# A change to a kernel

A Trainium2 kernel in raw Bass. Each change is traced through the code before it is run; then its result is given, and at the end why.

## The inputs

From the reference program:

~~~python
kernel_name = 'mk_xattn_ffn_d2_seqx_r4_4afe63'
~~~

The reference program's inputs, by name, type and shape:

~~~text
x: float32 [16, 128, 512]
ctx_1024: float32 [16, 128, 256]
fside_BxSx2_0: float32 [16, 128, 2]
L0_xattn_Wq: float32 [512, 2048]
L0_xattn_Wk: float32 [256, 2048]
L0_xattn_Wv: float32 [256, 2048]
L0_xattn_Wo: float32 [2048, 512]
L0_xattn_gq: float32 [128]
L0_xattn_gk: float32 [128]
L0_ffn_W1: float32 [1024, 512]
L0_ffn_b1: float32 [1024]
L0_ffn_W2: float32 [1024, 1024]
L0_ffn_b2: float32 [1024]
L0_ffn_W3: float32 [512, 1024]
L0_ffn_b3: float32 [512]
L1_xattn_Wq: float32 [512, 512]
L1_xattn_Wkv: float32 [256, 1024]
L1_xattn_Wout: float32 [512, 512]
L1_xattn_bout: float32 [512]
L1_ffn_W_q: float32 [512, 128]
L1_ffn_keys: float32 [2, 64, 64]
L1_ffn_down_embed: float32 [1024, 512]
L1_ffn_up_embed: float32 [1024, 512]
L1_ffn_gate_w: float32 [512, 2048]
L1_ffn_up_w: float32 [512, 2048]
L1_ffn_down_w: float32 [2048, 512]
~~~

## The kernel

This version passes the check below. Parts that the changes do not touch are left out, as marked.

~~~python
from contextlib import ExitStack
import concourse.bass as bass
from concourse import mybir
ALU = mybir.AluOpType
ACT = mybir.ActivationFunctionType
AX = mybir.AxisListType
F32 = mybir.dt.float32
F32R = mybir.dt.float32r
I32 = mybir.dt.int32
U32 = mybir.dt.uint32
P = 128
T = 2048
NB = 16
DM = 512
KD = DM // P
CD = 256
KC = CD // P
# ... lines 18 to 20 left out
AHEAD_FROM = 24
# ... lines 22 to 31 left out
def product(pe, out, pairs, first=True, last=True):
    terms = [t for a, b in pairs for t in part_products(a, b)]
    for n, (st, mv) in enumerate(terms):
        mm = pe.matmul(out, st, mv, start=first and n == 0, stop=last and n == len(terms) - 1)
    return mm
# ... lines 37 to 55 left out
def l0_attention(place, sem, bank, ident, ident_in, x, ctxT, wq, wk, wv, wo, gq, gk, x1):
    H, D, HALF, G = 16, 128, 8, 4
    W = HALF * D
    STEPS = 2 * NB
# ... lines 60 to 71 left out
    wqp = [parts(f"wq{g}", [P, KD, G * D]) for g in range(2)]
    wkp = [parts(f"wk{g}", [P, KC, G * D]) for g in range(2)]
    wvp = [parts(f"wv{g}", [P, KC, G * D]) for g in range(2)]
    wop = [parts(f"wo{g}", [P, G, DM]) for g in range(2)]
# ... lines 76 to 82 left out
    q_sb = [sb(f"q_sb{g}", [P, G * D], F32) for g in range(2)]
    k_sb = [sb(f"k_sb{g}", [P, G * D], F32) for g in range(2)]
    v_sb = [sb(f"v_sb{g}", [P, G * D], F32) for g in range(2)]
    qT_sb = [sb(f"qT_sb{g}", [P, G * P], F32) for g in range(2)]
    kT_sb = [sb(f"kT_sb{g}", [P, G * P], F32) for g in range(2)]
    junk = [sb(f"junk{g}", [P, 2 * G, P], mybir.dt.bfloat16) for g in range(2)]
    prob = [sb(f"prob{g}", [P, G, P], F32) for g in range(2)]
    pT_sb = [sb(f"pT_sb{g}", [P, G * P], F32) for g in range(2)]
    oTp = [parts(f"oT{g}", [P, G, P]) for g in range(2)]
# ... lines 92 to 97 left out
    ssq = [sb(f"ssq{g}", [P, 2, G], F32) for g in range(2)]
    rms = [sb(f"rms{g}", [P, 3, 2 * G], F32) for g in range(2)]
    constants = sb("constants", [P, 3, 2 * G], F32)
    mx = [sb(f"mx{g}", [P, 2, G], F32) for g in range(2)]
    den = [sb(f"den{g}", [P, 2, G], F32) for g in range(2)]
    names = """ident_loaded x_loaded ctx_loaded xres_loaded0 xres_loaded1 xres_loaded2 xres_loaded3 xres_loaded4 xres_loaded5
        g_loaded stats_ready ln_eps ln_ready xn_ready xT_turned xT_hi xT_lo ctx_hi ctx_split set eps_added0 eps_added1 stored
        s_turn y_begun y_ready y_added wq0_staged wv_staged wk_staged wq1_staged wo0_staged wo1_staged""".split()
    names += [f"{n}{g}" for g in range(2) for n in """q_made k_made v_made q_copied v_copied q_squared k_squared
# ... lines 107 to 110 left out
    S = {n: sem("a_" + n) for n in names}
    def at(n, s):
        return S[n], s + 1
    def there(s):
        return not isinstance(s, int) or 0 <= s < STEPS
# ... lines 116 to 128 left out
    def staged(n, h):
        raw = LANDS[h][load_of(n)]
        g = int(n[2])
        if load_of(n) != n:
            return raw.rearrange("p (k w) -> p k w", k=KC)[:, :, g * G * D:(g + 1) * G * D]
# ... lines 134 to 148 left out
    FIRST, LOOP0, END0, LOOP1, END1, LAST = -1, 3, NB - 2, NB + 2, AHEAD_FROM, STEPS + 1
# ... lines 150 to 160 left out
    def sync(sp, ahead):
# ... lines 162 to 165 left out
        def load_x(s):
            row = sp.snap((s - NB) * P)
            if not (isinstance(s, int) and s == NB):
                sp.wait_ge(*at("xn_ready", s - 1))
            sp.dma_start(x_in[:], x[bass.ds(row, P), :]).then_inc(S["x_loaded"], 16)
# ... lines 171 to 175 left out
        def store(s):
            row, col = sp.snap((s - NB) * P), sp.snap((s - NB) * DM)
            sp.wait_ge(S["y_added"], s + 1)
            sp.dma_start(x1[bass.ds(row, P), :], xres[:].rearrange("p b d -> p (b d)")[:, bass.ds(col, DM)]).then_inc(S["stored"], 16)
        def step(s, second_half=True, storing=True):
# ... lines 181 to 189 left out
            if second_half and there(s + 2):
                load_x(s + 2)
            if now == STEPS - 1:
# ... lines 193 to 195 left out
            if now is not None and AHEAD_FROM <= now < STEPS - 1:
# ... lines 197 to 213 left out
    def gpsimd(pool, ahead):
        def fetch(n, h, after=()):
            q, k, v, o = (w[h].rearrange("(k p) w -> p k w", p=P) for w in (wq, wk, wv, wo))
            src = {"wq0": q[:, :, 0:G * D], "wq1": q[:, :, G * D:W], "wv": v, "wk": k, "wo0": o[:, 0:G], "wo1": o[:, G:2 * G]}[n]
# ... lines 218 to 230 left out
        def root(s):
            pool.wait_ge(*at("stats_ready", s))
            pool.tensor_tensor(ln_t[:], mv[:, 1:2], constants[:, 2, 0:1], ALU.add).then_inc(S["ln_eps"], 1)
            pool.wait_ge(*at("ln_eps", s))
            pool.tensor_tensor(mv[:, 1:2], ln_t[:], constants[:, 1, 0:1], ALU.pow).then_inc(S["ln_ready"], 1)
        def step(s, roots=False):
            now = s if isinstance(s, int) else None
            if now == FIRST:
                for n in ("wq0", "wk", "wq1", "wv", "wo0", "wo1"):
                    fetch(n, 0)
                for i, value in enumerate((D * EPS, -0.5, EPS)):
                    pool.memset(constants[:, i, :], value).then_inc(S["set"], 1)
                pool.wait_ge(S["set"], 3)
                root(0)
                split_ctx(0)
                root(1)
            if there(s):
                means(s, 0)
            if now is not None and AHEAD_FROM < now < STEPS:
                ahead["gpsimd"](pool, now)
            if now == NB - 1:
                split_lo(pool, "wq0", 1)
                fetch("wq1", 1, after=[("wq0", 2)])
# ... lines 254 to 261 stand in the diff
                root(s + 2)
            if now == 0:
                fetch("wq0", 1, after=[("wq0", 1)])
                fetch("wv", 1, after=[("wk0", 1), ("wk1", 1)])
                fetch("wk", 1, after=[("wv0", 1), ("wv1", 1)])
            if now == NB - 1:
                fetch("wo0", 1, after=[("wk0", 2), ("wk1", 2)])
                fetch("wo1", 1, after=[("wq1", 2)])
        all_steps(pool, step, roots=True)
    def tensor(pe, ahead):
        def turn(out_bank, src, what):
            for j in range(4):
                t = pe.transpose(bank[out_bank][:, j * P:(j + 1) * P], src[:, j * P:(j + 1) * P], ident[:])
            t.then_inc(S[what], 1)
        def turn_x(s):
            if isinstance(s, int) and s == 0:
                pe.wait_ge(S["ident_loaded"], 16)
            pe.wait_ge(*at("xn_ready", s))
            turn(2, xn, "xT_turned")
        def queries(s, g):
            if g == 0:
                pe.wait_ge(*at("xT_lo", s))
            new_weights(pe, s, f"wq{g}")
            pairs = [((xTp[0][:, k, :], xTp[1][:, k, :]), (wqp[g][0][:, k, :], wqp[g][1][:, k, :])) for k in range(KD)]
            product(pe, bank[(7, 3)[g]][:], pairs).then_inc(S[f"q_made{g}"], 1)
        def keys(s, g):
            if isinstance(s, int) and s == 0 and g == 0:
# ... lines 289 to 295 stand in the diff
                if isinstance(s, int) and s == 1:
                    pe.wait_ge(*at("v_copied0", 0))
            else:
                pe.wait_ge(*at("q_copied1", s))
            new_weights(pe, s, f"wv{g}")
            pairs = [((ctxp[0][:, k, :], ctxp[1][:, k, :]), (wvp[g][0][:, k, :], wvp[g][1][:, k, :])) for k in range(KC)]
            product(pe, bank[(6, 3)[g]][:], pairs).then_inc(S[f"v_made{g}"], 1)
        def turn_q(s, g):
            if g == 0:
                pe.wait_ge(*at("q_copied0", s))
            elif there(s - 1):
                pe.wait_ge(*at("y_added", s - 1))
            turn((1, 0)[g], q_sb[g], f"q_turned{g}")
        def turn_k(s, g):
# ... lines 310 to 315 left out
        def score(s, g):
# ... lines 317 to 319 left out
            for j in range(G):
# ... lines 321 to 328 left out
        def mix(s, g):
            pe.wait_ge(*at(f"pT_copied{g}", s))
            if g == 1 and there(s + 1):
                pe.wait_ge(*at("v_copied0", s + 1))
            for j in range(G):
                c = slice(j * P, (j + 1) * P)
                mm = pe.matmul(bank[(0, 6)[g]][:, c], v_sb[g][:, c], pT_sb[g][:, c], start=True, stop=True)
            mm.then_inc(S[f"mixed{g}"], 1)
        def output(s, g):
            pe.wait_ge(*at(f"oT_lo{g}", s))
            new_weights(pe, s, f"wo{g}")
            pairs = [((oTp[g][0][:, j, :], oTp[g][1][:, j, :]), (wop[g][0][:, j, :], wop[g][1][:, j, :])) for j in range(G)]
            mm = product(pe, bank[0][:], pairs, first=g == 0, last=g == 1)
            mm.then_inc(S[("y_begun", "y_ready")[g]], 1)
        def step(s):
            now = s if isinstance(s, int) else None
            if there(s):
# ... lines 346 to 382 stand in the diff
            if there(s + 1) and not (isinstance(s, int) and s == FIRST):
                values(s + 1, 0)
            if there(s):
                turn_p(s, 0)
# ... lines 387 to 396 stand in the diff
            act.wait_ge(*at("xT_turned", s))
            if there(s - 1):
                act.wait_ge(*at("q_made1", s - 1))
            act.activation(flat(xTp[0]), bank[2][:], ACT.Copy).then_inc(S["xT_hi"], 1)
        def split_ctx(s):
            act.wait_ge(S["ctx_loaded"], 16 * (s + 1))
            if there(s - 1):
                act.wait_ge(*at("v_made1", s - 1))
            act.activation(ctxp[0][:], ctx_in[:], ACT.Copy).then_inc(S["ctx_hi"], 1)
        def square_q(s, g):
            act.wait_ge(*at(f"q_copied{g}", s))
            for j in range(G):
                a = act.activation(junk[g][:, j, :], q_sb[g][:, j * D:(j + 1) * D], ACT.Square, accum_out=ssq[g][:, 0, j:j + 1])
            a.then_inc(S[f"q_squared{g}"], 1)
# ... lines 411 to 417 stand in the diff
            act.wait_ge(*at(f"v_made{g}", s))
            act.activation(v_sb[g][:], bank[(6, 3)[g]][:], ACT.Copy).then_inc(S[f"v_copied{g}"], 1)
        def copy_qT(s, g):
            act.wait_ge(*at(f"q_turned{g}", s))
            act.activation(qT_sb[g][:], bank[(1, 0)[g]][:], ACT.Copy).then_inc(S[f"qT_copied{g}"], 1)
        def exps(s, g):
            act.wait_ge(*at(f"bias_ready{g}", s))
            for j in range(G):
                a = act.activation(prob[g][:, j, :], bank[(1, 3)[g]][:, j * P:(j + 1) * P], ACT.Exp,
                                   bias=mx[g][:, 1, j:j + 1], scale=rms[g][:, 0, j:j + 1],
                                   accum_out=den[g][:, 0, j:j + 1])
            a.then_inc(S[f"exped{g}"], 1)
        def split_o(s, g):
            act.wait_ge(*at(f"mixed{g}", s))
            act.activation(flat(oTp[g][0]), bank[(0, 6)[g]][:], ACT.Copy).then_inc(S[f"oT_hi{g}"], 1)
        def step(s):
            now = s if isinstance(s, int) else None
            if there(s - 1):
                split_o(s - 1, 0)
            if there(s) and now != 0:
# ... lines 438 to 447 stand in the diff
            if now is not None and AHEAD_FROM < now <= AHEAD_FROM + 4:
                ahead["split_hi"](act, now - AHEAD_FROM - 1)
            if now == NB - 1:
                split_hi(act, "wq0", 1)
            if now == NB:
# ... lines 453 to 464 stand in the diff
            if now == FIRST:
                split_ctx(0)
                split_hi(act, "wq0", 0)
            if there(s + 1):
                split_xT(s + 1)
            if now == FIRST:
                for n in ("wk0", "wk1", "wq1", "wv0", "wv1"):
                    split_hi(act, n, 0)
            if there(s):
                square_q(s, 1)
            if now == NB - 1:
                split_hi(act, "wk0", 1)
# ... lines 477 to 492 stand in the diff
            if now in (0, NB):
# ... lines 494 to 501 stand in the diff
        chain = [0]
        def then(ins):
            chain[0] = chain[0] + 1
            ins.then_inc(S["s_turn"], 1)
            dve.wait_ge(S["s_turn"], chain[0])
        def statistics(s):
            if isinstance(s, int):
                for i in {0: (0,), 1: (1,), 2: (2,), 4: (3, 4, 5)}.get(s, ()):
                    dve.wait_ge(S[f"xres_loaded{i}"], 16)
            if isinstance(s, int) and s == 1:
                dve.wait_ge(*at("xn_ready", 0))
            then(dve.bn_stats(bn[:], xres[:].rearrange("p b d -> p (b d)")[:, bass.ds(s * DM, DM)]))
            dve.bn_aggr(mv[:], bn[:]).then_inc(S["stats_ready"], 1)
        def layer_norm(s, first_half):
# ... lines 516 to 519 left out
                dve.wait_ge(*at("ln_ready", s))
                dve.tensor_copy(kept, mv[:])
                dve.tensor_scalar(xn[:], xres[:].rearrange("p b d -> p (b d)")[:, bass.ds(s * DM, DM)], mv[:, 0:1], mv[:, 1:2],
                                  ALU.subtract, ALU.mult).then_inc(S["xn_ready"], 1)
            else:
                dve.wait_ge(S["x_loaded"], 16 * (s - NB + 1))
                then(dve.tensor_copy(ln_now[:], kept))
                dve.tensor_scalar(xn[:], x_in[:], ln_now[:, 0:1], ln_now[:, 1:2], ALU.subtract, ALU.mult
                                  ).then_inc(S["xn_ready"], 1)
        def split_xT(s):
            dve.wait_ge(*at("xT_hi", s))
            dve.tensor_tensor(flat(xTp[1]), bank[2][:], flat(xTp[0]), ALU.subtract).then_inc(S["xT_lo"], 1)
        def copy_q(s, g):
            dve.wait_ge(*at(f"q_made{g}", s))
            dve.tensor_copy(q_sb[g][:], bank[(7, 3)[g]][:]).then_inc(S[f"q_copied{g}"], 1)
# ... lines 535 to 541 stand in the diff
            dve.wait_ge(*at(f"k_turned{g}", s))
            dve.tensor_scalar(kT_sb[g][:], bank[(6, 1)[g]][:], gqk[:, 2:3], None, ALU.mult).then_inc(S[f"kT_copied{g}"], 1)
        def maxima(s, g):
            dve.wait_ge(*at(f"scored{g}", s))
            then(dve.tensor_reduce(mx[g][:, 0, :], bank[(1, 3)[g]][:].rearrange("p (h k) -> p h k", h=G),
                                   AX.X, ALU.max))
            dve.scalar_tensor_tensor(mx[g][:, 1, :], mx[g][:, 0, :], -1.0, rms[g][:, 0, 0:G], ALU.mult, ALU.mult
                                     ).then_inc(S[f"bias_ready{g}"], 1)
        def normalise(s, g):
            dve.wait_ge(*at(f"exped{g}", s))
            then(dve.reciprocal(den[g][:, 1, :], den[g][:, 0, :]))
            dve.tensor_tensor(prob[g][:], prob[g][:], den[g][:, 1, :].unsqueeze(2).to_broadcast([P, G, P]),
                              ALU.mult).then_inc(S[f"normed{g}"], 1)
        def copy_pT(s, g):
            dve.wait_ge(*at(f"p_turned{g}", s))
# ... lines 557 to 563 left out
            dve.tensor_tensor(r, r, bank[0][:], ALU.add).then_inc(S["y_added"], 1)
        def step(s, first_half=False):
            now = s if isinstance(s, int) else None
            dve.sem_clear(S["s_turn"])
            chain[0] = 0
            if there(s - 1):
                maxima(s - 1, 1)
            if now == FIRST:
                statistics(0)
            if there(s + 1):
                layer_norm(s + 1, first_half or now == NB - 2)
            if now == FIRST:
                statistics(1)
            if now == 0:
                split_lo(dve, "wv0", 0)
# ... lines 579 to 584 stand in the diff
                split_lo(dve, "wo1", 1)
# ... lines 586 to 618 stand in the diff
                split_xT(s + 1)
            if now == FIRST:
                for n in ("wk0", "wk1", "wq1"):
                    split_lo(dve, n, 0)
            if there(s):
                copy_kT(s, 0)
            if there(s - 1):
                add_y(s - 1)
# ... lines 627 to 633 stand in the diff
            if now in (0, NB):
                split_lo(dve, "wo0", now // NB)
# ... lines 636 to 646 stand in the diff
            if there(s):
                copy_kT(s, 1)
# ... lines 649 to 656 stand in the diff
    HID = 1024
    KH = HID // P
    CH = 512
# ... lines 660 to 666 stand in the diff
                      + " relu0 2 relu1 2 h21_lo 2 b12 .0625 bn .03125 mv .03125 root .03125 constants .03125")
    def sb(name, shape, dtype):
        return place("f_" + name, shape, dtype, spots[name])
    def parts(name, shape):
        return sb(name + "_hi", shape, F32R), sb(name + "_lo", shape, F32R)
    w1p = parts("w1", [P, KD, HID])
    w2p = [parts(f"w2{n}", [P, KH, P]) for n in range(KH)]
    w3p = [parts(f"w3{n}", [P, 2, DM]) for n in range(KH // 2)]
    stage = [sb(f"stage{i}", [P, PIECE], F32) for i in range(2)]
    x_in = [sb(f"x_in{i}", [P, DM], F32) for i in range(2)]
    res = [sb(f"res{i}", [P, DM], F32) for i in range(2)]
    xTp = parts("xT", [P, KD, CH])
    h1p = parts("h1", [P, KH, CH])
    h2p = [parts(f"h2{i}", [P, CH]) for i in range(2)]
    relu = [sb(f"relu{i}", [P, CH], F32) for i in range(2)]
    b12 = sb("b12", [P, 2, KH], F32)
# ... lines 683 to 685 left out
    rooted = sb("root", [P, 2], F32)
# ... lines 687 to 690 left out
    S = {n: sem("f_" + n) for n in names}
    def tile_of(c, j):
        return TPC * c + j + 1
    def hid(c, layer, m):
        return 2 * KH * c + layer * KH + m + 1
# ... lines 696 to 719 left out
    def split_hi(act, i):
        act.wait_ge(S[f"w_first{i}" if i < 2 else f"w_staged{i % 2}"], 16 * max(1, i // 2))
        if ORDER[i] in FREE:
            act.wait_ge(A[FREE[ORDER[i]]], 2 * NB)
        act.activation(home(i, 0), raw(i), ACT.Copy).then_inc(S["w_hi"], 1)
    def split_lo(pool, i):
        pool.wait_ge(S["w_hi"], i + 1)
        pool.tensor_tensor(home(i, 1), raw(i), home(i, 0), ALU.subtract).then_inc(S["w_cut"], 1)
    def load_x(sp, c, j):
        row = sp.snap((c * TPC + j) * P)
        if not (isinstance(c, int) and c == 0 and j < 2):
            sp.wait_ge(S["xT_turned"], tile_of(c, j) - 2)
        sp.dma_start(x_in[j % 2][:], x1[bass.ds(row, P), :]).then_inc(S[f"x_loaded{j % 2}"], 16)
    def kept_in(j, last):
        return x_in[j % 2] if last and j >= 2 else res[j % 2]
    def kept_there(c, j, last):
        if last and j >= 2:
            return S[f"x_loaded{j % 2}"], 16 * (2 * NC + 1)
        return S[f"res_loaded{j % 2}"], 16 * (2 * c + j // 2 + 1)
    def loads_ahead(sp, s):
        if s == AHEAD_FROM:
# ... lines 741 to 754 stand in the diff
            row = sp.snap((c * TPC + j) * P)
            if last and j >= 2:
                sp.wait_ge(S["xT_turned"], tile_of(c, j))
            elif not (first and j < 2):
                sp.wait_ge(S[f"stored{j % 2}"], 16 * (2 * c + j // 2))
            there, _ = kept_there(c, j, last)
            sp.dma_start(kept_in(j, last)[:], x1[bass.ds(row, P), :]).then_inc(there, 16)
        def store(c, j, last=False):
            row = sp.snap((c * TPC + j) * P)
            sp.wait_ge(S["y_added"], tile_of(c, j))
            sp.dma_start(x2[bass.ds(row, P), :], kept_in(j, last)[:]).then_inc(S[f"stored{j % 2}"], 16)
        def step(c, first=False):
            load_res(c, 0, first)
            load_res(c, 1, first)
            for j in range(TPC):
                load_x(sp, c + 1, j)
# ... lines 771 to 774 left out
        sp.wait_ge(A["stored"], 16 * NB)
        sp.dma_start(b3r[:], b3).then_inc(S["b3_loaded"], 16)
        step(0, first=True)
# ... lines 778 to 784 left out
        for j in range(TPC):
            store(NC - 1, j, last=True)
        for i in range(2):
            sp.wait_ge(S[f"stored{i}"], 16 * 2 * NC)
    def root(pool, c, j):
        pool.wait_ge(S["stats_ready"], tile_of(c, j))
        pool.tensor_tensor(rooted[:, j % 2:j % 2 + 1], mv[:, j % 2, 1:2], constants[:, 0:1], ALU.add).then_inc(S["eps_added"], 1)
        pool.wait_ge(S["eps_added"], tile_of(c, j))
        pool.tensor_tensor(mv[:, j % 2, 1:2], rooted[:, j % 2:j % 2 + 1], constants[:, 1:2], ALU.pow).then_inc(S["ln_ready"], 1)
    def gpsimd_ahead(pool, s):
        if s == AHEAD_FROM + 1:
            pool.memset(constants[:, 0:1], EPS).then_inc(S["set"], 1)
            pool.memset(constants[:, 1:2], -0.5).then_inc(S["set"], 1)
        if s <= AHEAD_FROM + 4:
# ... lines 799 to 810 stand in the diff
            pool.tensor_tensor(kept_in(j, last)[:], kept_in(j, last)[:], b3r[:], ALU.add).then_inc(S["bias_added"], 1)
        def step(c, first=False, last=False):
            if not first:
                add_bias(c - 1, 2)
                add_bias(c - 1, 3)
            add_bias(c, 0, last)
            add_bias(c, 1, last)
            if not last and not first:
                for j in range(TPC):
                    root(pool, c + 1, j)
        for i in range(4, len(ORDER)):
            if i in (9, 13):
                root(pool, 1, (i - 9) // 2)
                root(pool, 1, (i - 9) // 2 + 1)
# ... lines 825 to 828 left out
        step(0, first=True)
# ... lines 830 to 835 left out
    def turn_x(pe, c, j):
# ... lines 837 to 842 left out
    def hidden1(pe, c, m):
        first = isinstance(c, int) and c == 0
# ... lines 845 to 851 left out
        pairs = [((w1p[0][:, k, cols], w1p[1][:, k, cols]), (xTp[0][:, k, :], xTp[1][:, k, :])) for k in range(KD)]
        product(pe, bank[HB[m % 2]][:], pairs).then_inc(S["h_made"], 1)
    def tensor(pe, ahead):
        def hidden2(c, m, first):
# ... lines 856 to 858 left out
            for k in range(KH):
# ... lines 860 to 862 left out
                mm = product(pe, bank[HB[m % 2]][:], [pair], first=k == 0, last=k == KH - 1)
            mm.then_inc(S["h_made"], 1)
        def output(c, m, first):
# ... lines 866 to 868 left out
            if m == 0 and first:
                pe.wait_ge(A["y_added"], 2 * NB)
            elif m == 0:
                pe.wait_ge(S["y_added"], tile_of(c, 0) - 1)
            for j in range(TPC):
                rows = slice(j * P, (j + 1) * P)
                mm = product(pe, bank[j][:], [((h2p[m % 2][0][:, rows], h2p[m % 2][1][:, rows]),
                                               (w3p[m // 2][0][:, m % 2, :], w3p[m // 2][1][:, m % 2, :]))], first=m == 0, last=m == KH - 1)
            mm.then_inc(S["y_made"], 1)
        def step(c, first=False, last=False):
            for m in range(BEGUN if first else 0, KH):
                hidden1(pe, c, m)
            for m in range(KH):
# ... lines 882 to 884 left out
                if not last and m in (2, 6):
                    turn_x(pe, c + 1, m // 2 - 1)
                    turn_x(pe, c + 1, m // 2)
                if last:
                    ahead["tensor"](pe, m)
            output(c, KH - 1, first)
        step(0, first=True)
# ... lines 892 to 894 left out
    def split_x_hi(act, c, j):
        act.wait_ge(S["xT_turned"], tile_of(c, j))
        out = xTp[0][:, :, j * P:(j + 1) * P]
        act.activation(out, tile_bank(c, j).rearrange("p (k t) -> p k t", k=KD), ACT.Copy).then_inc(S["xT_hi"], 1)
    def hidden_hi(act, c, layer, m):
        if isinstance(c, int) and c == 0 and m == 0:
            if layer == 0:
                act.wait_ge(S["b12_loaded"], 32)
            else:
                act.wait_ge(A["stored"], 16 * NB)
        act.wait_ge(S["h_made"], hid(c, layer, m))
        if layer == 1 and m >= 2:
            act.wait_ge(S["y_made"], KH * c + m - 1)
        out = h1p[0][:, m, :] if layer == 0 else h2p[m % 2][0][:]
        act.activation(out, bank[HB[m % 2]][:], ACT.Relu, bias=b12[:, layer, m:m + 1]).then_inc(S["h_hi"], 1)
    def scalar(act, ahead):
# ... lines 911 to 917 stand in the diff
                        split_hi(act, i)
                if last:
                    ahead["scalar"](act, 0, m)
            for m in range(KH):
                hidden_hi(act, c, 1, m)
                if first:
                    for i in SLOTS.get((1, m), ()):
                        split_hi(act, i)
                if last:
                    ahead["scalar"](act, 1, m)
                if not last and m in (2, 6):
                    split_x_hi(act, c + 1, m // 2 - 1)
                    split_x_hi(act, c + 1, m // 2)
        step(0, first=True)
# ... lines 932 to 935 left out
    def statistics(dve, c, j):
# ... lines 937 to 943 left out
    def layer_norm(dve, c, j):
# ... lines 945 to 947 left out
    def split_x_lo(dve, c, j):
        dve.wait_ge(S["xT_hi"], tile_of(c, j))
        hi, lo = (p[:, :, j * P:(j + 1) * P] for p in xTp)
        dve.tensor_tensor(lo, tile_bank(c, j).rearrange("p (k t) -> p k t", k=KD), hi, ALU.subtract).then_inc(S["xT_lo"], 1)
    def hidden_lo(dve, c, layer, m):
        if not (isinstance(c, int) and c == 0 and layer == 0 and m < 2):
            dve.wait_ge(S["h_lo"], hid(c, layer, m) - 2)
        hi, lo = (p[:, m, :] if layer == 0 else p[:] for p in (h1p if layer == 0 else h2p[m % 2]))
        dve.wait_ge(S["h_hi"], hid(c, layer, m))
        dve.tensor_scalar(relu[m % 2][:], bank[HB[m % 2]][:], b12[:, layer, m:m + 1], 0.0, ALU.add, ALU.max
                          ).then_inc(S["relu_ready"], 1)
        dve.wait_ge(S["relu_ready"], hid(c, layer, m))
        dve.tensor_tensor(lo, relu[m % 2][:], hi, ALU.subtract).then_inc(S["h_lo"], 1)
    def vector(dve, ahead):
        def add_y(c, j, last=False):
            dve.wait_ge(S["bias_added"], tile_of(c, j))
            dve.wait_ge(S["y_made"], KH * (c + 1))
            dve.tensor_tensor(kept_in(j, last)[:], kept_in(j, last)[:], bank[j][:], ALU.add).then_inc(S["y_added"], 1)
# ... lines 966 to 972 stand in the diff
                if last:
                    ahead["vector"](dve, 0, m)
            for m in range(KH):
                if not last and m in (0, 4):
                    statistics(dve, c + 1, m // 2)
                    statistics(dve, c + 1, m // 2 + 1)
                if not last and m in (1, 5):
                    layer_norm(dve, c + 1, m // 2)
                    layer_norm(dve, c + 1, m // 2 + 1)
                hidden_lo(dve, c, 1, m)
                if not last and m in (2, 6):
                    split_x_lo(dve, c + 1, m // 2 - 1)
                    split_x_lo(dve, c + 1, m // 2)
                if last:
                    ahead["vector"](dve, 1, m)
        step(0, first=True)
# ... lines 989 to 999 left out
    def attention_over(engine):
        engine.wait_ge(S["y_made"], KH)
# ... lines 1002 to 1005 left out
    ahead = {"loads": loads_ahead, "gpsimd": gpsimd_ahead, "root": root, "turn_x": turn_x, "hidden1": hidden1, "split_hi": split_hi,
             "split_x_hi": split_x_hi, "hidden_hi": hidden_hi, "statistics": statistics, "layer_norm": layer_norm,
             "split_x_lo": split_x_lo, "hidden_lo": hidden_lo}
    return over, ahead, {"sync": sync, "gpsimd": gpsimd, "tensor": tensor, "scalar": scalar, "vector": vector}
def l1_attention(place, sem, bank, score_banks, ident, over, x2, ctxT, pos, wq, wkv, wo, bo, wr, keys_in, x3):
    H, D, PAD = 32, 16, 32
    ROT = D // 2
# ... lines 1013 to 1035 left out
    cos2 = sb("cos2", [P, NB, D], F32)
    sin2 = sb("sin2", [P, NB, D], F32)
    cos_now = sb("cos_now", [P, D], F32)
    qk = [sb(f"qk{i}", [P, H, D], F32) for i in range(2)]
    rotA = [sb(f"rotA{i}", [P, H, D], F32) for i in range(2)]
    rotB = [sb(f"rotB{i}", [P, H, D], F32) for i in range(2)]
# ... lines 1042 to 1044 left out
    ones = sb("ones", [P, 3 * D], F32)
# ... lines 1046 to 1062 left out
    loads = """x_loaded0 x_loaded1 x_loaded2 x_loaded3 x_loaded4 x_loaded5 x_loaded6 ctx_loaded pos_loaded bo_loaded w_staged keys_loaded stored""".split()
    names = """w_hi w_cut set pads_set stats_ready ln_eps ln_ready
        xn_ready xT_turned xT_hi xT_lo ctx_hi ctx_lo q_made k_made v_made q_copied k_copied v_copied rotA0 rotA1 rotB0
# ... lines 1066 to 1069 left out
    S = {n: sem("l_" + n) for n in loads + ["cleared"] + names}
# ... lines 1071 to 1087 left out
    def load_x(sp, i):
        tiles = TILES[i]
        sp.dma_start(x_all[:, tiles, :], x2.rearrange("(b p) d -> p b d", p=P)[:, tiles, :]).then_inc(S[f"x_loaded{i}"], 16)
# ... lines 1091 to 1101 left out
    def loads_ahead(sp):
# ... lines 1103 to 1108 left out
        for i in range(4):
            load_x(sp, i)
        load_weights(sp, 2)
        over["hidden_made"](sp, 1, 3)
        load_x(sp, 4)
        over["hidden_made"](sp, 1, 4)
        load_x(sp, 5)
        over["hidden_made"](sp, 1, 7)
        sp.dma_start(bor[:], bo).then_inc(S["bo_loaded"], 16)
    def sync(sp, ahead):
        def store(s):
            row = sp.snap(s * P)
            sp.wait_ge(*at("y_added", s))
            sp.dma_start(x3[bass.ds(row, P), :], x_of(s)).then_inc(S["stored"], 16)
# ... lines 1123 to 1131 left out
        load_x(sp, 6)
# ... lines 1133 to 1136 left out
    def root(pool, s):
        pool.wait_ge(*at("stats_ready", s))
        pool.tensor_tensor(ln_t[:], mv[:, 1:2], constants[:, 0:1], ALU.add).then_inc(S["ln_eps"], 1)
        pool.wait_ge(*at("ln_eps", s))
        pool.tensor_tensor(mv[:, 1:2], ln_t[:], constants[:, 1:2], ALU.pow).then_inc(S["ln_ready"], 1)
# ... lines 1142 to 1144 left out
    def by_cosine(pool, s, i):
# ... lines 1146 to 1149 left out
        pool.tensor_tensor(rotA[i][:], qk[i][:], cos_now[:].unsqueeze(1).to_broadcast([P, H, D]), ALU.mult).then_inc(S[f"rotA{i}"], 1)
# ... lines 1151 to 1161 left out
    def gpsimd_ahead(pool):
# ... lines 1163 to 1168 left out
        for i, value in enumerate((0.0, 1.0, 0.0)):
            pool.memset(ones[:, i * D:(i + 1) * D], value).then_inc(S["pads_set"], 1)
# ... lines 1171 to 1175 left out
        for t in range(2):
            root(pool, t)
        by_cosine(pool, 0, 0)
        by_cosine(pool, 0, 1)
        root(pool, 2)
# ... lines 1181 to 1183 left out
    def gpsimd(pool, ahead):
# ... lines 1185 to 1191 left out
        def step(s):
# ... lines 1193 to 1202 left out
            if there(s + 4):
                root(pool, s + 4)
# ... lines 1205 to 1210 left out
        root(pool, 3)
# ... lines 1212 to 1226 left out
    def project(pe, b, act, kt, wp, cols, what):
        pairs = [((act[0][:, k, :], act[1][:, k, :]), (wp[0][:, k, cols], wp[1][:, k, cols])) for k in range(kt)]
        product(pe, bank[b][:], pairs).then_inc(S[what], 1)
    def x_bank(s):
        return {0: 6, 1: 7}.get(s, 4) if isinstance(s, int) else 4
    def turn_x(pe, s):
# ... lines 1233 to 1247 left out
    def keys(pe, s):
# ... lines 1249 to 1255 left out
        project(pe, 6, ctxp, KC, wkvp, slice(0, DM), "k_made")
# ... lines 1257 to 1274 left out
    def score(pe, s, f):
# ... lines 1276 to 1279 left out
        for t in range(4):
            for j in range(4):
                rows = slice(PAD * j, PAD * j + D)
# ... lines 1283 to 1290 left out
    def score_shifted(pe, s, f):
# ... lines 1292 to 1294 left out
        for t in range(4):
            for j in range(4):
                rows = slice(PAD * j, PAD * j + D + 1)
# ... lines 1298 to 1308 left out
    def sum_up(pe, s):
# ... lines 1310 to 1314 left out
        for f in range(2):
            for j in range(4):
                mm = pe.matmul(bank[6][PAD * j:PAD * (j + 1), :], ones[:, D * (1 - f):D * (3 - f)],
# ... lines 1318 to 1343 left out
    def route_queries(pe, c):
# ... lines 1345 to 1353 left out
        pairs = [((wrp[0][:, k, :], wrp[1][:, k, :]), (yT_of(c, 0, k), yT_of(c, 1, k))) for k in range(KD)]
        product(pe, bank[(5, 4, 5, 1)[c]][:], pairs).then_inc(S["rq_made"], 1)
# ... lines 1356 to 1365 left out
    def tensor_ahead(pe, m):
        if m == 3:
            free_to_use(pe)
            turn_x(pe, 0)
# ... lines 1370 to 1372 left out
        if m == 5:
            turn_x(pe, 1)
# ... lines 1375 to 1379 left out
    def tensor(pe, ahead):
        def step(s):
# ... lines 1382 to 1415 left out
            if there(s + 3):
                turn_x(pe, s + 3)
# ... lines 1418 to 1426 left out
        turn_x(pe, 2)
# ... lines 1428 to 1447 left out
    def copy_qk(act, s, i):
        act.wait_ge(*at(("q_made", "k_made")[i], s))
# ... lines 1450 to 1453 left out
    def copy_v(act, s):
# ... lines 1455 to 1459 left out
        own = v_sb[:].rearrange("p h w -> p (h w)").rearrange("p (g u d) -> p g u d", u=4, d=D)[:, :, 0:4:3, :]
        act.activation(own, bank[5][:].rearrange("p (g f d) -> p g f d", f=2, d=D), ACT.Copy
# ... lines 1462 to 1471 left out
    def exps(act, s, f):
        act.wait_ge(*at(f"shifted{f}", s))
        act.activation(probT[f][:].rearrange("p j t q -> p (j t q)"), score_banks, ACT.Exp, scale=D ** -0.5
# ... lines 1475 to 1603 left out
    def statistics(dve, s):
# ... lines 1605 to 1609 left out
    def layer_norm(dve, s):
# ... lines 1611 to 1614 left out
    def copy_cosines(dve, s):
        if there(s - 1):
            dve.wait_ge(*at("rotA1", s - 1))
        dve.tensor_copy(cos_now[:], cos2[:].rearrange("p b d -> p (b d)")[:, bass.ds(s * D, D)]
# ... lines 1619 to 1623 left out
    def by_sine(dve, s, i):
        dve.wait_ge(*at(("q_copied", "k_copied")[i], s))
        t = sin2[:].rearrange("p b d -> p (b d)")[:, bass.ds(s * D, D)].rearrange("p (r k) -> p r k", k=2)
# ... lines 1627 to 1631 left out
    def rope(dve, s, i):
# ... lines 1633 to 1636 left out
        dve.tensor_tensor(roped[i][:, :, 0:D], rotA[i][:], rotB[i][:], ALU.add).then_inc(S[f"roped{i}"], 1)
    def maxima(dve, s, f):
        dve.wait_ge(*at(f"scored{f}", s))
        m = roped[0][:].rearrange("p (t j) w -> p j t w", j=4)[:, :, 4 * f:4 * f + 4, D]
# ... lines 1641 to 1665 left out
        before = t - 2 if isinstance(t, int) and t > SHORT else t - 1
# ... lines 1667 to 1683 left out
    def vector_ahead(dve, layer, m):
# ... lines 1685 to 1694 left out
        if layer == 1 and m == 2:
            statistics(dve, 0)
            layer_norm(dve, 0)
            statistics(dve, 1)
        if layer == 1 and m == 3:
            x_lo(dve, 0)
            layer_norm(dve, 1)
            statistics(dve, 2)
# ... lines 1703 to 1710 left out
        if layer == 1 and m == 6:
            copy_cosines(dve, 1)
            layer_norm(dve, 2)
            statistics(dve, 3)
        if layer == 1 and m == 7:
            by_sine(dve, 1, 0)
    def vector(dve, ahead):
        def step(s):
# ... lines 1719 to 1734 left out
            if there(s + 3):
                layer_norm(dve, s + 3)
            if there(s + 4):
                statistics(dve, s + 4)
# ... lines 1739 to 1777 left out
    ahead = {"first_load": first_load, "loads": loads_ahead, "gpsimd": gpsimd_ahead, "tensor": tensor_ahead, "scalar": scalar_ahead, "vector": vector_ahead}
    known = {"stored": S["stored"], "s_turn": S["s_turn"], "keys_loaded": S["keys_loaded"], "r_kept": S["r_kept"], "z_ready": S["z_ready"],
# ... lines 1780 to 1782 left out
PAIRS, NC, TPC = INTER // (J * P), T // CH, CH // P
W = J * P
NG, ND = KD * W, J * DM
def l1_mlp_experts(place, sem, bank, before, x3, table, gate, up, down, iota, out):
    TOP, NE, SLOTS, PER = 8, 1024, 6, 2
    STEPS = PAIRS * NC
# ... lines 1789 to 1794 left out
    spots |= spots_of(200, "junk 2 hot 1 row .5 share .5 dot .5 act_of .5 coef .5") | spots_of(206.96875, "iota .03125")
# ... lines 1796 to 1805 left out
    junk = sb("junk", [P, PER, DM], mybir.dt.bfloat16)
# ... lines 1807 to 1812 left out
    which = sb("which", [P, 4, TOP], U32)
# ... lines 1814 to 1828 left out
    S = {n: sem("m_" + n) for n in names}
    S |= {n: before[n] for n in ("stored", "s_turn")}
# ... lines 1831 to 1848 left out
    taken = [[] for _ in range(2 * STEPS)]
    for g in range(GROUPS):
        taken[FIRST + g * (2 * STEPS - FIRST) // GROUPS].append(g)
# ... lines 1852 to 1859 left out
    def sync(sp):
        def load_x(t):
            if t >= 2:
                sp.wait_ge(S["dotted"], (t - 1) * TOP // PER)
            sp.dma_start(x_in[t % 2][:], x3[t * P:(t + 1) * P, :]).then_inc(S[f"x_loaded{t % 2}"], 16)
        load_weights(sp, 1)
        sp.wait_ge(S["stored"], 16 * NB)
        load_x(0)
        load_x(1)
        tiles, pair = 2, 2
        for n in range(2 * STEPS):
# ... lines 1871 to 1873 left out
            if taken[n] and tiles < NB and tile_of(taken[n][-1]) == tiles - 1:
                load_x(tiles)
                tiles += 1
        for t in range(NB):
            sp.wait_ge(S["y_added"], TPC * (PAIRS - 1) * NC + t + 1)
            sp.wait_ge(S["spent"], (t + 1) * TOP // PER)
            sp.dma_start(out[t * P:(t + 1) * P, :], y[:, t, :]).then_inc(S["stored"], 16)
        sp.wait_ge(S["stored"], 2 * 16 * NB)
    def gate_and_up(pe, n, c, slot, j):
# ... lines 1883 to 1889 left out
        product(pe, bank[2 * j][:], [([gate_of(slot, q, k, j) for q in range(2)], xs[k]) for k in range(KD)]
                ).then_inc(S["gate_made"], 1)
        product(pe, bank[2 * j + 1][:], [([up_of(slot, q, k, j) for q in range(2)], xs[k]) for k in range(KD)]
# ... lines 1893 to 1897 left out
    def tensor(pe):
        def down(n, slot, j, first=False):
            pe.wait_ge(S["prod_lo"], J * n + j + 1)
            for b in range(TPC):
# ... lines 1902 to 1904 left out
                mm = product(pe, bank[4 + b][:], [([prodp[j][q][:, rows] for q in range(2)],
# ... lines 1906 to 1930 left out
        down(STEPS - 1, 1, J - 1)
# ... lines 1932 to 1947 left out
    def scalar(act):
# ... lines 1949 to 1961 left out
        for n in range(STEPS):
# ... lines 1963 to 1971 left out
    def gpsimd(pool):
# ... lines 1973 to 1982 left out
        ahead = SLOTS // PER
        for n in range(2 * STEPS):
# ... lines 1985 to 2010 left out
    def vector(dve):
# ... lines 2012 to 2060 left out
        def dots(g):
# ... lines 2062 to 2065 left out
            for k in picks(g):
                slot, lap = (t * TOP + k) % SLOTS, (t * TOP + k) // SLOTS
                dve.wait_ge(S[f"got{slot}"], 16 * (lap + 1))
                d = dve.scalar_tensor_tensor(junk[:, k % PER, :], x_in[t % 2][:], ln[:, 2 * t:2 * t + 1], ring[slot][:, 0:DM],
# ... lines 2070 to 2086 left out
        for n in range(STEPS):
            dve.sem_clear(S["s_turn"])
            chain[0] = 0
            for j in range(J):
                if n:
                    multiply(dve, n, j)
                if j == 0 and n:
                    if n == 1:
                        dve.wait_ge(S["stored"], 16 * NB)
# ... lines 2096 to 2109 left out
        add_y(STEPS - 1)
    ahead = {"first_load": first_load, "tensor": tensor_ahead, "multiplied": multiplied, "scalar": scalar_ahead, "vector": vector_ahead}
# ... lines 2112 to 2120 left out
def build(nc, a, out):
# ... lines 2122 to 2124 left out
    with ExitStack() as top:
# ... lines 2126 to 2134 left out
        bank = [four_banks[:, 512 * i:512 * (i + 1)] for i in range(4)]
# ... lines 2136 to 2143 left out
        free = [s for n, s in done.items() if not n.rstrip("012345").endswith(("loaded", "staged", "stored"))]
# ... lines 2145 to 2225 left out
~~~

## The check

Each version is built for the chip and then run in the instruction-level simulator with its race detector on. The run must end, and the outputs must be finite and agree with the reference within bounds. A version can fail by a data race, a semaphore race, a deadlock, NaN or inf, wrong values, a read of memory that it has not written, or a refusal by the build. The simulator fills memory that was never written with NaN and refuses most reads of bytes that still belong to an earlier tile.

## Change 1, to the kernel above

~~~diff
--- before.py
+++ after.py
@@ -254,8 +254,6 @@
                 split_lo(pool, "wv0", 1)
             if there(s):
                 means(s, 1)
-            if now == STEPS - 1:
-                ahead["root"](pool, 0, 3)
             if now != FIRST and there(s + 1):
                 split_ctx(s + 1)
             if roots and now != FIRST:
@@ -289,7 +287,7 @@
                 pe.wait_ge(*at("ctx_split", 0))
             new_weights(pe, s, f"wk{g}")
             pairs = [((ctxp[0][:, k, :], ctxp[1][:, k, :]), (wkp[g][0][:, k, :], wkp[g][1][:, k, :])) for k in range(KC)]
-            product(pe, bank[(5, 4)[g]][:], pairs).then_inc(S[f"k_made{g}"], 1)
+            product(pe, bank[(4, 5)[g]][:], pairs).then_inc(S[f"k_made{g}"], 1)
         def values(s, g):
             if g == 0:
                 pe.wait_ge(*at("ctx_split", s))
@@ -346,37 +344,39 @@
                 keys(s, 0)
             if there(s + 1):
                 turn_x(s + 1)
-            if now == STEPS - 1:
-                ahead["turn_x"](pe, 0, 0)
             if there(s - 1):
                 output(s - 1, 0)
                 if now == STEPS:
-                    ahead["hidden1"](pe, 0, 0)
+                    ahead["hidden1"](pe, 0, 2)
                 turn_p(s - 1, 1)
             if there(s):
                 keys(s, 1)
             if now == STEPS:
-                ahead["hidden1"](pe, 0, 1)
+                ahead["hidden1"](pe, 0, 3)
             if there(s - 1):
                 mix(s - 1, 1)
-            if now == STEPS - 1:
-                ahead["turn_x"](pe, 0, 1)
             if there(s):
                 queries(s, 1)
+                if now == STEPS - 1:
+                    ahead["turn_x"](pe, 0, 2)
                 turn_k(s, 0)
             if now == STEPS:
-                ahead["hidden1"](pe, 0, 2)
+                ahead["hidden1"](pe, 0, 4)
             if there(s - 1):
                 output(s - 1, 1)
             if there(s):
                 score(s, 0)
+                if now == STEPS - 1:
+                    ahead["turn_x"](pe, 0, 3)
                 if now == 0:
                     values(0, 0)
                 values(s, 1)
             if now == STEPS - 1:
-                ahead["turn_x"](pe, 0, 2)
+                ahead["hidden1"](pe, 0, 0)
             if there(s + 1):
                 queries(s + 1, 0)
+            if now == STEPS - 2:
+                ahead["turn_x"](pe, 0, 0)
             if there(s):
                 turn_q(s, 1)
                 turn_k(s, 1)
@@ -387,10 +387,12 @@
                 score(s, 1)
             if there(s + 1):
                 turn_q(s + 1, 0)
+            if now == STEPS - 2:
+                ahead["turn_x"](pe, 0, 1)
             if there(s):
                 mix(s, 0)
             if now == STEPS - 1:
-                ahead["turn_x"](pe, 0, 3)
+                ahead["hidden1"](pe, 0, 1)
         all_steps(pe, step)
     def scalar(act, ahead):
         def split_xT(s):
@@ -411,7 +413,7 @@
         def square_k(s, g):
             act.wait_ge(*at(f"k_made{g}", s))
             for j in range(G):
-                a = act.activation(junk[g][:, G + j, :], bank[(5, 4)[g]][:, j * D:(j + 1) * D], ACT.Square,
+                a = act.activation(junk[g][:, G + j, :], bank[(4, 5)[g]][:, j * D:(j + 1) * D], ACT.Square,
                                    accum_out=ssq[g][:, 1, j:j + 1])
             a.then_inc(S[f"k_squared{g}"], 1)
         def copy_v(s, g):
@@ -438,10 +440,9 @@
                 copy_v(s, 0)
             if there(s - 1):
                 exps(s - 1, 1)
-            if now == STEPS - 1:
-                ahead["split_x_hi"](act, 0, 0)
             if now == STEPS:
-                ahead["hidden_hi"](act, 0, 0, 0)
+                for m in range(1, 4):
+                    ahead["hidden_hi"](act, 0, 0, m)
             if there(s):
                 square_k(s, 0)
                 copy_qT(s, 0)
@@ -453,12 +454,10 @@
                 split_hi(act, "wv1", 1)
             if there(s - 1):
                 split_o(s - 1, 1)
-            if now == STEPS:
-                ahead["hidden_hi"](act, 0, 0, 1)
             if there(s):
                 square_k(s, 1)
             if now == STEPS - 1:
-                ahead["split_x_hi"](act, 0, 1)
+                ahead["split_x_hi"](act, 0, 2)
                 ahead["split_hi"](act, 4)
             if now == NB - 1:
                 split_hi(act, "wv0", 1)
@@ -477,16 +476,18 @@
                 split_hi(act, "wk1", 1)
             if now in (0, NB):
                 split_hi(act, "wo0", now // NB)
+            if now == STEPS - 1:
+                ahead["split_x_hi"](act, 0, 3)
             if there(s):
                 exps(s, 0)
-            if now == STEPS - 1:
-                ahead["split_x_hi"](act, 0, 2)
             if there(s + 1) and now != FIRST:
                 split_ctx(s + 1)
             if now == 0:
                 copy_v(0, 0)
             if there(s):
                 copy_v(s, 1)
+                if now == STEPS - 2:
+                    ahead["split_x_hi"](act, 0, 0)
                 copy_qT(s, 1)
             if now == NB - 1:
                 split_hi(act, "wq1", 1)
@@ -494,8 +495,10 @@
                 split_hi(act, "wo1", now // NB)
             if there(s + 1):
                 square_q(s + 1, 0)
+            if now == STEPS - 2:
+                ahead["split_x_hi"](act, 0, 1)
             if now == STEPS - 1:
-                ahead["split_x_hi"](act, 0, 3)
+                ahead["hidden_hi"](act, 0, 0, 0)
                 ahead["split_hi"](act, 5)
         all_steps(act, step)
     def vector(dve, ahead):
@@ -535,7 +538,7 @@
         def norm_k(s, g):
             dve.wait_ge(*at(f"rms_ready{g}", s))
             dve.tensor_tensor(k_sb[g][:].rearrange("p (h d) -> p h d", h=G),
-                              bank[(5, 4)[g]][:].rearrange("p (h d) -> p h d", h=G),
+                              bank[(4, 5)[g]][:].rearrange("p (h d) -> p h d", h=G),
                               rms[g][:, 0, G:2 * G].unsqueeze(2).to_broadcast([P, G, D]), ALU.mult
                               ).then_inc(S[f"k_normed{g}"], 1)
         def copy_kT(s, g):
@@ -579,6 +582,8 @@
                 split_lo(dve, "wv1", 0)
             if there(s - 1):
                 split_o(s - 1, 0)
+            if now == STEPS:
+                ahead["hidden_lo"](dve, 0, 0, 0)
             if now == NB:
                 split_lo(dve, "wq1", 1)
             if now == NB + 1:
@@ -586,33 +591,34 @@
             if there(s - 1):
                 normalise(s - 1, 1)
                 copy_pT(s - 1, 1)
-            if now == STEPS - 3:
+            if now == STEPS - 4:
                 ahead["statistics"](dve, 0, 0)
                 ahead["statistics"](dve, 0, 1)
-            if now == STEPS - 2:
+            if now == STEPS - 3:
                 ahead["layer_norm"](dve, 0, 0)
                 ahead["layer_norm"](dve, 0, 1)
             if now == STEPS - 1:
-                ahead["split_x_lo"](dve, 0, 0)
+                ahead["split_x_lo"](dve, 0, 1)
+                ahead["statistics"](dve, 0, 2)
             if now == STEPS:
-                ahead["hidden_lo"](dve, 0, 0, 0)
+                ahead["hidden_lo"](dve, 0, 0, 1)
+                ahead["hidden_lo"](dve, 0, 0, 2)
             if first_half and now != FIRST:
                 statistics(s + 2)
             if there(s):
                 norm_k(s, 0)
             if now == STEPS - 1:
-                ahead["statistics"](dve, 0, 2)
+                ahead["layer_norm"](dve, 0, 2)
+                ahead["statistics"](dve, 0, 3)
             if now == NB:
                 split_lo(dve, "wv1", 1)
             if there(s - 1):
                 split_o(s - 1, 1)
-            if now == STEPS:
-                ahead["hidden_lo"](dve, 0, 0, 1)
             if there(s):
                 copy_q(s, 1)
             if now == STEPS - 1:
-                ahead["split_x_lo"](dve, 0, 1)
-                ahead["layer_norm"](dve, 0, 2)
+                ahead["split_x_lo"](dve, 0, 2)
+                ahead["layer_norm"](dve, 0, 3)
             if now == FIRST:
                 split_lo(dve, "wq0", 0)
             if there(s + 1):
@@ -627,7 +633,7 @@
             if there(s):
                 maxima(s, 0)
             if now == STEPS - 1:
-                ahead["statistics"](dve, 0, 3)
+                ahead["split_x_lo"](dve, 0, 3)
             if now == NB - 1:
                 split_lo(dve, "wk0", 1)
                 split_lo(dve, "wk1", 1)
@@ -636,11 +642,10 @@
             if there(s):
                 norm_k(s, 1)
                 normalise(s, 0)
-            if now == STEPS - 1:
-                ahead["split_x_lo"](dve, 0, 2)
-                ahead["layer_norm"](dve, 0, 3)
             if there(s + 1):
                 copy_q(s + 1, 0)
+            if now == STEPS - 2:
+                ahead["split_x_lo"](dve, 0, 0)
             if now == FIRST:
                 dve.wait_ge(S["g_loaded"], 32)
                 then(dve.scalar_tensor_tensor(gqk[:, 2:3], gqk[:, 0:1], float(D) ** 0.5, gqk[:, 1:2], ALU.mult, ALU.mult))
@@ -649,8 +654,6 @@
                 copy_pT(s, 0)
             if now == 0:
                 split_lo(dve, "wo1", 0)
-            if now == STEPS - 1:
-                ahead["split_x_lo"](dve, 0, 3)
         all_steps(dve, step, first_half=True)
     return S, {"sync": sync, "gpsimd": gpsimd, "tensor": tensor, "scalar": scalar, "vector": vector}
 def l0_ffn(place, sem, bank, ident, A, x1, w1, b1, w2, b2, w3, b3, x2):
@@ -660,7 +663,7 @@
     NC, TPC = T // CH, CH // P
     PIECE = 1024
     HB = (4, 5)
-    BEGUN = 3
+    BEGUN = 5
     spots = spots_of(0, "xT_hi 8 xT_lo 8 h1_hi 16 h1_lo 16 " + " ".join(f"w2{n}_hi 4 w2{n}_lo 4" for n in range(6))
                      + " w1_hi 16 w1_lo 16 stage0 4 stage1 4 x_in0 2 x_in1 2 res0 2 res1 2 b3 2 h20_hi 2 h20_lo 2 h21_hi 2")
     spots |= spots_of(152, "w26_hi 4 w26_lo 4 w27_hi 4 w27_lo 4 " + " ".join(f"w3{n}_hi 4 w3{n}_lo 4" for n in range(4))
@@ -741,14 +744,16 @@
             sp.wait_ge(A["stored"], 16 * 8)
             fetch(sp, 0)
             fetch(sp, 1)
-        if s == AHEAD_FROM + 4:
-            sp.wait_ge(A["stored"], 16 * 12)
+        if s == AHEAD_FROM + 3:
+            sp.wait_ge(A["stored"], 16 * 11)
             load_x(sp, 0, 0)
             load_x(sp, 0, 1)
+        if s == AHEAD_FROM + 4:
             sp.dma_start(b12[:, 0, :], b1).then_inc(S["b12_loaded"], 16)
             sp.dma_start(b12[:, 1, :], b2).then_inc(S["b12_loaded"], 16)
+        if s == 2 * NB - 2:
+            load_x(sp, 0, 2)
         if s == 2 * NB - 1:
-            load_x(sp, 0, 2)
             load_x(sp, 0, 3)
     def sync(sp, ahead):
         def load_res(c, j, first=False, last=False):
@@ -799,12 +804,13 @@
             i = s - AHEAD_FROM - 1
             split_lo(pool, i)
             fetch(pool, i + 2)
-        if s == 2 * NB - 3:
+        if s == 2 * NB - 4:
             pool.wait_ge(S["set"], 2)
             root(pool, 0, 0)
             root(pool, 0, 1)
         if s == 2 * NB - 1:
             root(pool, 0, 2)
+            root(pool, 0, 3)
     def gpsimd(pool, ahead):
         def add_bias(c, j, last=False):
             pool.wait_ge(*kept_there(c, j, last))
@@ -911,7 +917,7 @@
         SLOTS = {(0, 4): (6,), (0, 5): (7,), (0, 7): (8,), (1, 0): (9,), (1, 1): (10,), (1, 2): (11,), (1, 3): (12,),
                  (1, 4): (13,), (1, 5): (14, 15)}
         def step(c, first=False, last=False):
-            for m in range(2 if first else 0, KH):
+            for m in range(4 if first else 0, KH):
                 hidden_hi(act, c, 0, m)
                 if first:
                     for i in SLOTS.get((0, m), ()):
@@ -966,7 +972,7 @@
         def step(c, first=False, last=False):
             dve.sem_clear(S["s_turn"])
             chain[0] = 0
-            for m in range(2 if first else 0, KH):
+            for m in range(3 if first else 0, KH):
                 hidden_lo(dve, c, 0, m)
                 if not first and 2 <= m < 2 + TPC:
                     add_y(c - 1, m - 2)
~~~

### Trace

1. Hunks in order.
- Pool: the late `ahead["root"](pool, 0, 3)` goes.
- `keys`, `square_k`, `norm_k`: K banks change from (5,4) to (4,5).
- PE: FFN `turn_x(0,0..1)` moves to step 30, `turn_x(0,2..3)` moves within step 31, `hidden1(0,0..1)` moves to step 31 and `hidden1(0,2..4)` to step 32.
- ACT: `split_x_hi` 0 and 1 move to step 30, 2 and 3 stay in 31; `hidden_hi` m=0 in 31, m=1..3 in 32.
- DVE: statistics 0,1 at step 28, layer_norm 0,1 at 29, `split_x_lo(0,0)` at 30, the rest at 31; `hidden_lo` m=0..2 at 32.
- `BEGUN` 3 to 5; SP loads earlier; pool roots at 28 and 31; loop starts 2 to 4 (ACT) and 2 to 3 (DVE).

2. K banks. The writer `bank[(4, 5)[g]]` and both readers, `square_k` and `norm_k`, change together. `keys` itself waits on nothing but `ctx_split` at s=0 and, through `new_weights`, the weights, so reuse rests on PE order. K0 of step s goes into bank 4 after `turn_k(s-1,0)`, which needs the normalised K0, and K1 into bank 5 after `turn_k(s-1,1)`. Does P transposed use 4 or 5? `turn_p` and `copy_pT` have their bank lines left out. `turn_p(s-1,1)` sits just before `keys(s,1)` and after `keys(s,0)`, with nothing in `keys` to hold it back, so the passing version could have had it in neither bank. `turn_p(s,0)` comes after both `turn_k` of s and before `mix(s,0)`, which waits `pT_copied0`; the next `keys` follow that mix. For the ordinary steps the swap closes whichever of the two it uses.

3. Early `hidden1`. At step 31 PE runs `turn_k(31,0)`, `output(30,1)`, `score(31,0)`, `turn_x(0,3)`, `values(31,1)`, `hidden1(0,0)`. That matmul writes `HB[0]`, bank 4. Its old contents, K0, are dead since `turn_k(31,0)`; without the swap K1 would still be live there, so the swap has a purpose. `hidden1(0,1)` writes bank 5 after `turn_k(31,1)` and `mix(31,0)`, so a P transposed in 5 would also be dead. A P transposed in bank 4 would overwrite h0; that line is not printed.

4. SP loads. At s=27, `sp.wait_ge(A["stored"], 16 * 11)` asks for stores 16..26, the same rule as 8 at s=24 and 12 at s=28, so the SP is not held by a store it issues later. Can `x_in` still belong to the residual? `spots_of(0, ...)` adds to 48 + 48 + 32 = 128 KiB before `stage0`, so `x_in0` and `x_in1` lie at 136 to 140 KiB. `stage` at 128 to 136 was already free after 8 stores. If these overlay `xres` (2 KiB a tile), stage takes at most tiles 4..7 and `x_in` at most 8 and 9, which 11 stores cover. `load_x(0,2)` at s=30 waits `xT_turned` 1, from PE step 30; `load_x(0,3)` at 31 waits 2, also step 30. The count closes.

5. Statistics and roots. DVE at 28 takes statistics 0,1 after `copy_pT(27,1)`. Pool at 28 has done `means(28,0)`, then `split_lo(3)`, which needs ACT's `split_hi(3)` of the same step, then roots 0,1 on `stats_ready` 1 and 2. DVE reaches both statistics before `norm_k(28,0)`, so it needs nothing pool does later. `layer_norm` at 29 finds `ln_ready` 2. Pool at 31 does roots 2 and 3 between `means(31,0)` and `means(31,1)`. Could root 3 block `means(31,1)` for ever? It needs `statistics(0,3)`, behind `norm_k(31,0)` (served by `means(31,0)`), `layer_norm(0,2)` (root 2) and `x_loaded1` (step 4). None needs `means(31,1)`. No cycle.

6. Step 30 trip. PE: `queries(31,0)`, `turn_x(0,0)`, `turn_q(30,1)`, and so on, `turn_q(31,0)`, `turn_x(0,1)`, `mix(30,0)`. ACT runs `split_x_hi(0,0)` after `copy_v(30,1)`, and its producer precedes `turn_q(30,1)`, so `copy_qT(30,1)` is reached. DVE runs `copy_q(31,0)`, then `split_x_lo(0,0)`; `turn_q(31,0)` waits that copy. `split_x_hi(0,1)` closes ACT's step. All resolve.

Banks of these transposes come from `tile_bank`, left out. Bank 2 is free once `queries(31,0)` has passed `xT_lo`, and bank 7 once `turn_q(31,0)` has passed `q_copied0`; the two insertion points match exactly those releases. Whether `turn_p(30,1)` uses the same bank as tile 1 cannot be read here.

7. Step 31 trip. `turn_x(0,2)` needs `layer_norm(0,2)`, reached after `norm_k(31,0)`. ACT's `split_x_hi(0,2)` follows `square_k(31,1)`, whose `keys(31,1)` is earlier on PE. DVE then does `copy_q(31,1)`, `split_x_lo(0,2)`, `layer_norm(0,3)`, `copy_kT(31,0)`, `add_y(30)`, `maxima(31,0)`, `split_x_lo(0,3)`. PE's `score(31,0)` gets `kT_copied0`, then `turn_x(0,3)` gets its norm. `split_x_hi(0,3)` stands before `exps(31,0)` and needs only that transpose. `hidden1(0,0)` then has four tiles split. `norm_k(31,1)` waits `means(31,1)`, free by step 5. No cycle.

8. Step 32 trip. PE: `output(31,0)`, h2 in bank 4, `turn_p(31,1)`, h3 in bank 5, `mix(31,1)`, h4 in bank 4, `output(31,1)`. h2 needs h0 consumed: ACT did it at the end of 31, and DVE's `hidden_lo` 0 follows `split_o(31,0)`. h3 needs `hidden_lo` 1, which follows `copy_pT(31,1)`, whose transpose precedes h3 on PE. h4 needs `hidden_lo` 2, placed before `split_o(31,1)`. ACT waits for h_made 2, 3, 4 before `split_o(31,1)`; none of those three matmuls is behind `mix(31,1)`. It resolves. The start counts agree: five matmuls and `BEGUN = 5`, four `hidden_hi` and `range(4`, three `hidden_lo` and `range(3`; the first slot key is (0,4), so no weight split is skipped.

9. SBUF written earlier: `xT` and `h1` take 0 to 48 KiB. The attention layout is not printed, so whether that is dead space by then cannot be read here. `relu1` is written slightly earlier within step 32, and `bn` and `mv` one step earlier; their neighbours are left out. `b12` loads at 28 with the wait for 11 already behind it.

10. PSUM collisions: the Trainium skill's PSUM page says two engines in one bank and quadrant at once raise an error. Each printed handover has a semaphore: `turn_k` for K, `h_made` for the readers of h. The release waits of `hidden1` lie in left-out lines.

11. Weighing: no printed line yields a cycle, a stale count or an uncovered bank. The riskiest new access is `hidden1(0,0)` in bank 4 at step 31, closed by `turn_k(31,0)` ahead of it unless `turn_p(31,0)` also uses bank 4. The early `turn_x(0,1)` sharing a bank with P of half 1 is the second risk. The forecast is a pass, with a data race as the main alternative.

Verdict before the run: it passes the check (chance of passing: 66 in 100).

### Result

The version passed the check. It also gave the right result on a Trainium2 chip.

## Why change 1 passed

A near version failed with a semaphore race:

~~~text
SemaphoreRace: SP (I-394) waits for semaphore $122 a_stored >= 160, which can be met by SP (I-386) (incremented it to 160) and also by SP (I-392) (incremented it to 176): on hardware the wait may pass after either.
~~~

From that version to this one:

~~~diff
--- before.py
+++ after.py
@@ -746,5 +746,5 @@
             fetch(sp, 1)
         if s == AHEAD_FROM + 3:
-            sp.wait_ge(A["stored"], 16 * 10)
+            sp.wait_ge(A["stored"], 16 * 11)
             load_x(sp, 0, 0)
             load_x(sp, 0, 1)
~~~

The place most easily broken is the moved SP wait. `a_stored` is a counter raised by 16 per x1 store, and `loads_ahead` waits on it before `load_x(sp, 0, 0)` overwrites its buffer. At `s == AHEAD_FROM + 3`, step 27, the passing version has `sp.wait_ge(A["stored"], 16 * 11)`, that is 176.

The near version asked for 160. Its message shows SP I-386 raising the semaphore to 160 and I-392 raising it to 176, with the wait I-394 able to pass on either. Two stores can be in flight on one semaphore, and the Trainium skill's DMA page says their engine completions mix: a count of 160 may include parts of the eleventh store while the tenth is unfinished. The wait has to count every increment issued before it that is not ordered after the increments it counts, and nothing orders the eleventh store's increment after the tenth's. Stores 16 to 26 make 11, so 176 is that total, and nothing later can have added to it.

The same rule gives 8 at step 24 and 12 at step 28 in the kernel before the change. `store` and its `dma_start` are printed, but the line of the SP's step that calls `store` is left out; the message shows the eleventh store (the rise to 176) issued before the wait. The rule comes from the message and the DMA page, the counts from the printed waits and the message.

The moved PE, ACT and DVE work showed no fault in the run, and the version was also right on a chip.

The trace in hindsight. Step 4 decided it: it counted the stores 16 to 26 as 11 and set that beside 8 and 12. It used the count to rule out a hold and to cover the overlay, and did not ask whether a smaller count could be met by two stores, which is what the near version shows. Step 1 has a slip, since `hidden1(0, 2)` already stood in step 32 and merely comes earlier in it. Steps 2, 3, 6 and 11 rested on the left-out banks of `turn_p` and `tile_bank`, step 9 on the unprinted attention layout, and step 10 on left-out waits of `hidden1`. The result settles those doubts: no race appeared over banks 4 and 5 or the early `turn_x`.

To carry over. When a wait on a semaphore shared by several DMAs moves to an earlier step, recount the increments issued before it and wait for that full total, unless the increments left out are ordered after the ones counted; without that order, a smaller multiple of 16 can be met by a mix of two transfers even where it would cover the bytes needed.
